# A change to a kernel

A Trainium2 kernel in raw Bass. Each change is traced through the code before it is run; then its result is given, and at the end why.

## The inputs

From the reference program:

~~~python
kernel_name = 'mk_gnn_resnorm_d1_gnn_r16_9d0d69'
_drawn_inputs = setup_inputs
def setup_inputs(seed: int=0):
    np.random.seed(seed)
    _w = jnp.asarray
    def _rec_inputs():
        import jax
        import jax.numpy as jnp
        _gk = jax.random.key(seed)
        x = -0.0003713 + 1 * jax.random.normal(jax.random.fold_in(_gk, 1), (6250, 256), jnp.float32)
        src = jax.random.randint(jax.random.fold_in(_gk, 2), (100000,), 0, 6250, jnp.int32)
        dst = jax.random.randint(jax.random.fold_in(_gk, 3), (100000,), 0, 6250, jnp.int32)
        _o = jnp.argsort(dst, stable=True)
        src = src[_o]
        dst = dst[_o]
        return (x, src, dst)
    x, src, dst = _rec_inputs()
    def _L0_gnn_setup():
        import jax, jax.numpy as jnp
        import numpy as np
        N_NODES = 3125
        def _gcn_layer(h_in, W, b, src, dst, norm_edge, n_nodes):
            h = h_in @ W
            msg = h[src] * norm_edge[:, None]
            agg = jax.ops.segment_sum(msg, dst, num_segments=n_nodes)
            return agg + b
        key = jax.random.key(seed)
        ks = jax.random.split(key, 8)
        n, c_in, c_out = (N_NODES, 256, 256)
        hid = 2 * c_out
        E = 50000
        x = jax.random.normal(ks[0], (n, c_in), dtype=jnp.float32)
        edge_index = jax.random.randint(ks[1], (2, E), 0, n, dtype=jnp.int64)
        def glorot(k, fan_in, fan_out):
            s = jnp.sqrt(6.0 / (fan_in + fan_out)).astype(jnp.float32)
            return jax.random.uniform(k, (fan_in, fan_out), jnp.float32, -s, s)
        return {'x': x, 'edge_index': edge_index, 'W1': glorot(ks[2], c_in, hid), 'b1': jnp.zeros((hid,), jnp.float32), 'W2': glorot(ks[3], hid, hid), 'b2': jnp.zeros((hid,), jnp.float32), 'W3': glorot(ks[4], hid, c_out), 'b3': jnp.zeros((c_out,), jnp.float32)}
    _L0_gnn_all = _L0_gnn_setup()
    _L0_gnn_in = {k: v for k, v in _L0_gnn_all.items() if k in ('W1', 'b1', 'W2', 'b2', 'W3', 'b3')}
    del _L0_gnn_all
    return {'x': x, 'src': src, 'dst': dst, 'L0_gnn_W1': _L0_gnn_in['W1'], 'L0_gnn_b1': _L0_gnn_in['b1'], 'L0_gnn_W2': _L0_gnn_in['W2'], 'L0_gnn_b2': _L0_gnn_in['b2'], 'L0_gnn_W3': _L0_gnn_in['W3'], 'L0_gnn_b3': _L0_gnn_in['b3']}
def setup_inputs(seed=0):
    import zlib
    import numpy as np
    out = dict(_drawn_inputs(seed))
    spreads = {'L0_gnn_b1': (0.0, 0.267), 'L0_gnn_b2': (0.0, 0.1), 'L0_gnn_b3': (0.0, 0.1)}
    factors = {'L0_gnn_W1': 8.0}
    for name, (base, spread) in spreads.items():
        noise = np.random.default_rng([zlib.crc32(name.encode()), seed]).standard_normal(out[name].shape)
        drawn = base * np.exp(spread * noise) if base else spread * noise
        out[name] = jnp.asarray(drawn.astype(out[name].dtype))
    for name, factor in factors.items():
        out[name] = (out[name] * factor).astype(out[name].dtype)
    return out
~~~

## The kernel

This version passes the check below. Parts that the changes do not touch are left out, as marked.

~~~python
from contextlib import ExitStack
import concourse.bass as bass
from concourse import mybir
from concourse.alu_op_type import AluOpType as ALU
F32 = mybir.dt.float32
BF16 = mybir.dt.bfloat16
U8 = mybir.dt.uint8
F32R = mybir.dt.float32r
I32 = mybir.dt.int32
ACT = mybir.ActivationFunctionType
AX = mybir.AxisListType
P = 128
SLOTS = 18
FRONT = 9
# ... lines 15 to 18 left out
ORDER = [*range(0, SURE - 1), *range(SURE, SLOTS), SURE - 1]
# ... lines 20 to 22 left out
SIDE = 4
# ... lines 24 to 26 left out
DENSE_1 = 10
DENSE = 28
QUAD = 4
PARTS = 3
NONE = 255
PAIRS = 8
PIECES = [(0, 13), (13, 25), (25, 37), (37, 49)]
LN_EPS = 1e-5
def gnn_program(nc, x, src, dst, W1, b1, W2, b2, W3, b3, out):
    N, C = x.shape
    E = src.shape[0]
    HID = W1.shape[1]
# ... lines 39 to 48 left out
    KC, KH = C // P, HID // P
# ... lines 50 to 54 left out
    CHUNKS = DENSE * P // (P * QUAD)
    SPAN = P * QUAD // HALF
    PER_HALF = HALF // QUAD
    QUADS = T * QUAD
    GATHER_1 = T - DENSE_1
    PER = 3
    MACRO = GATHER_1 - PER * DENSE_1
# ... lines 62 to 69 left out
    assert CHUNKS * SPAN == 2 * DENSE and T < HALF and (QUAD - 1) * HALF + T <= NONE and DENSE % 2 == 0
    assert COLS > CH + 1 and 2 * PAIRS == PER_HALF and 2 * CHUNKS <= 2 * PAIRS and CHUNKS * P <= COLS
# ... lines 72 to 74 left out
    assert MACRO % 2 and (DENSE - DENSE_1) % 2 == 0 and DENSE_1 % 2 == 0
    ROUND, STARTS = 14, (0, 3, 5, 7, 10, 12)
    ROUNDS = (DENSE - DENSE_1) // len(STARTS)
    assert ROUNDS * len(STARTS) == DENSE - DENSE_1 and ROUNDS * ROUND < T - 6 and len(STARTS) % 2 == 0 and ROUND % 2 == 0
    ctx = ExitStack()
    with ctx:
        def sb(name, shape, dt=F32):
            return ctx.enter_context(nc.sbuf_tensor(name, shape, dt))
        def sem(name):
            return ctx.enter_context(nc.semaphore(name))
# ... lines 85 to 126 left out
        steps = sel[:, :, :].rearrange("p a b -> p (a b)")[:, 0:HALVES * SIDE // 2].bitcast(BF16).rearrange(
            "p (j c) -> p j c", j=HALVES)
        with nc.sbuf_tensor("pairs_r", [P, 2, T, C], F32R) as pairs_r:
# ... lines 130 to 147 left out
        at_l = PER_HALF * QUADS // 2
        hot_j = raw_flat[:, 0:at_l].bitcast(BF16).rearrange("p (k j c) -> p k j c", j=QUADS, c=SIDE)
        hot_l = raw_flat[:, at_l:at_l + PER_HALF * P // 2].bitcast(BF16).rearrange("p (k j c) -> p k j c", j=P, c=SIDE)
# ... lines 151 to 154 left out
        hot_v = [w.bitcast(BF16).rearrange("p (k j c) -> p k j c", j=HALF + HALVES, c=SIDE) for w in work]
# ... lines 156 to 159 left out
        before = big[:, T * C + COLS:T * C + COLS + (T + 1) * RA].rearrange("p (t a) -> p t a", a=RA)
        in_tile = work[1][:, 0:SLOTS * T].rearrange("p (k t) -> p k t", t=T)
        of_tile = work[1][:, SLOTS * T:2 * SLOTS * T].rearrange("p (k t) -> p k t", t=T)
        late_hot = work[1][:, 0:P * SLOTS // 2].bitcast(BF16).rearrange(
            "p (k j) -> p k j", j=P)
        first_hot = work[0][:, 0:P * SLOTS // 2].bitcast(BF16).rearrange(
# ... lines 166 to 168 left out
        j_ids = sb("j_ids", [P, QUADS], I32)
# ... lines 170 to 179 left out
        j_steps = away_flat[:, 0:QUADS * SIDE].rearrange("p (j c) -> p j c", c=SIDE)
        p_steps = away_flat[:, QUADS * SIDE:(QUADS + P) * SIDE].rearrange("p (j c) -> p j c", c=SIDE)
# ... lines 182 to 201 left out
        odd = sb("odd", [1, 2, T])
# ... lines 203 to 207 left out
        keep = sb("keep", [P, SLOTS], I32)
# ... lines 209 to 211 left out
        late = sb("late", [P, P])
# ... lines 213 to 227 left out
        sd = sb("sd", [P, 1])
        rstd = sb("rstd", [P, 1])
        ps_acc = ctx.enter_context(nc.psum_tensor("ps_acc", [P, HID], F32))
        ps_T = ctx.enter_context(nc.psum_tensor("ps_T", [P, HID], F32))
        ps_h = ctx.enter_context(nc.psum_tensor("ps_h", [P, 512], F32))
        ps_o = ctx.enter_context(nc.psum_tensor("ps_o", [P, HID], F32))
        ps_e = [ctx.enter_context(nc.psum_tensor(f"ps_e{i}", [P, 512], F32)) for i in range(2)]
        ps_d = ctx.enter_context(nc.psum_tensor("ps_d", [P, 512], F32))
# ... lines 236 to 246 stand in the diff
        next_in = sem("next_in")
        src_in = sem("src_in")
        dst_float = sem("dst_float")
        src_float = sem("src_float")
        src_turned = sem("src_turned")
        src_kept = sem("src_kept")
        split_i = sem("split_i")
        split_done = sem("split_done")
# ... lines 255 to 323 left out
        key_kept = sem("key_kept")
        hots_ready = sem("hots_ready")
        pair_built = sem("pair_built")
        pair_kept = sem("pair_kept")
# ... lines 328 to 362 left out
        def half_in(o):
            for u, start in enumerate(STARTS):
                if o - start in (0, 1):
                    return u, o - start
        def complete_in(o):
            return STARTS.index(o - 2) if o - 2 in STARTS else None
        PAIRS_OF = [(0, 12), (12, 24), (24, 32), (32, 40), (40, 46), (46, T)]
        def place_of(q, layer_1):
            if layer_1:
                return q + DENSE - DENSE_1 - 1
            return DENSE - 1 if isinstance(q, int) and q == DENSE_1 else q - DENSE_1 - 1
        def in_bytes(j):
            return not DENSE - DENSE_1 - 1 <= j < DENSE - 1
        def nth_window(phase, t, per, w):
            return (phase * T + t) * per + w
# ... lines 378 to 382 left out
        def _(sp):
# ... lines 384 to 422 left out
            def phases(per):
                for phase in range(3):
# ... lines 425 to 429 left out
                    def own_rows(t, n=None, late=True):
                        if n is None:
                            n = nth(phase, t) if per > 1 else nth_of_windows(phase, t)
                        sp.wait_ge(acc_used, n + 1)
                        if per == 1 and late:
                            sp.wait_ge(slots_used, USED * n + 3)
                        sp.dma_start(acc[:, 0:width], table[phase][bass.ds(t * P, P), :]).then_inc(own_in, 16)
                    def store(t, s):
                        sp.wait_ge(made_ready, s + 1)
                        its = made[:, 0:WIDTH[phase + 1]]
                        if phase == 1 and per == 1:
# ... lines 441 to 455 left out
                    def residual(t, n, before):
                        if before is not None:
# ... lines 458 to 464 left out
                    def dense_residual(j, n, before):
                        if before is not None:
# ... lines 467 to 473 left out
                    def rows_and_store(t, s, *pieces, n=None):
                        before = t - 1 if n is None else n - 1
# ... lines 476 to 481 left out
                    def macro(m, of):
                        for b in range(PER):
# ... lines 484 to 491 left out
                            elif isinstance(m, int) and m == DENSE_1 - 1 and b == PER - 1:
# ... lines 493 to 496 left out
                    if phase < 2 and per > 1:
# ... lines 498 to 500 left out
                    elif phase == 0:
# ... lines 502 to 509 left out
                        with sp.Fori(0, DENSE_1 // 2 - 1) as i:
                            for u in range(2):
                                macro(2 * i + u + 1, 1 - u)
                        macro(DENSE_1 - 1, 1)
                        store(tile_of_dense(DENSE_1 - 1), flow_of_last())
                        store(T - 1, T - 1)
                    elif phase == 1:
                        def stores(i, o, first=False):
                            for late, pieces in enumerate(((0, 1), (2, 3))):
                                for was in range(2):
                                    u = complete_in(o - late + ROUND * was)
                                    if u is not None and not (first and was):
                                        q = DENSE_1 + len(STARTS) * (i - was) + u
# ... lines 523 to 541 left out
                    elif per > 1:
# ... lines 543 to 551 left out
                    else:
                        residual(0, P, None)
                        dense_residual(0, P, None)
                        def group(g, last=False):
                            for d in range(DENSE_OF):
# ... lines 557 to 561 left out
                                if d < GROUP:
                                    t = GROUP * g + d
                                    if not (last and d == GROUP - 1):
                                        own_rows(t + 1, late=False)
# ... lines 566 to 571 left out
                if per > 1:
# ... lines 573 to 584 left out
        def _(pool):
            nc.gpsimd.iota(few[:, :], pattern=[[1, P]], base=0, channel_multiplier=0).then_inc(iota_done, 1)
            nc.gpsimd.iota(row_i[:, :], pattern=[[0, 1]], base=0, channel_multiplier=1).then_inc(iota_done, 1)
            nc.gpsimd.iota(mask_i, pattern=[[-HALF, SPAN], [QUAD, P]], base=0, channel_multiplier=-1).then_inc(iota_done, 1)
            nc.gpsimd.iota(late_ids[:, :], pattern=[[1, P]], base=LATE, channel_multiplier=0).then_inc(iota_done, 1)
            nc.gpsimd.iota(j_ids[:, :], pattern=[[1, T], [HALF, QUAD]], base=0, channel_multiplier=0).then_inc(iota_done, 1)
# ... lines 591 to 613 left out
            def window(phase, v, of, need, nodes=T * P, in_parts=False, afresh=False):
# ... lines 615 to 617 left out
                if need is None or afresh:
# ... lines 619 to 628 left out
                for k in range(STAY, SLOTS):
                    if need is None or k < SURE:
# ... lines 631 to 697 left out
        def _(v_):
            v = nc.vector
            done = [0]
            def step(ins):
                done[0] += 1
                ins.then_inc(dve, 1)
# ... lines 704 to 718 left out
            v.tensor_scalar(end_mask, mask_i, -QUAD, None, ALU.is_gt).then_inc(masks_done, 1)
            v.tensor_copy(steps[:, :, :], steps_f[:, 0:HALVES].unsqueeze(2).broadcast_to([P, HALVES, SIDE])).then_inc(steps_done, 1)
            v_.wait_ge(dst_in, 16 * 3)
            v.tensor_copy(dst_f, raw_dst[:, :, :].rearrange("p a b -> p (a b)")).then_inc(dst_float, 1)
            for a in range(RA):
                v_.wait_ge(edge_turned, a + 1)
                v.tensor_copy(dstT[:, a * P:(a + 1) * P], ps_e[a % 2][:, 0:P]).then_inc(edge_kept, 1)
# ... lines 726 to 733 left out
            with v_.Fori(0, HSTEPS) as i:
                for b in range(2):
                    v_.wait_ge(hot_used, 2 * i + b + 1)
                    c0 = (2 * i + b) * HOT
                    def aside(of, wide):
                        return of[:, bass.ds(c0, HOT_DVE)].rearrange("p (k c) -> p k c", c=SIDE).unsqueeze(2).broadcast_to(
                            [P, HOT_DVE // SIDE, wide, SIDE])
                    v.tensor_tensor(hot_v[b][:, :, 0:HALF, :],
                                    steps[:, 0:HALF, :].unsqueeze(1).broadcast_to([P, HOT_DVE // SIDE, HALF, SIDE]),
                                    aside(lo, HALF), ALU.is_equal)
                    v.tensor_tensor(hot_v[b][:, :, HALF:, :],
                                    steps[:, :, :].unsqueeze(1).broadcast_to([P, HOT_DVE // SIDE, HALVES, SIDE]),
# ... lines 746 to 756 left out
            v.tensor_scalar(deg[:, :, :], ps_d[0:HALF, 0:HALVES].rearrange("p (t h) -> p h t", h=2), 1.0, None,
                            ALU.add).then_inc(deg_done, 1)
            step(v.tensor_copy(in_half[:, :], ps_d[0:HALF, 0:HALVES]))
# ... lines 760 to 776 left out
            step(v.tensor_copy(first_f[:, 0, :], ps_acc[:, 0:CHUNKS]))
            step(v.tensor_scalar(first_i[:, :], first_f[:, 0, :], float(P), None, ALU.add))
            v.tensor_scalar(key_rows[:, :], first_i[:, :], 7, None, ALU.arith_shift_right)
            for i, far in enumerate(SHIFTS):
                ins = v.tensor_scalar(bits[:, i, :], first_i[:, :], far, None, ALU.bitwise_and)
            ins.then_inc(key_rows_done, 1)
            def indices(base, of):
                v.tensor_copy(idx[:, of, :], srcT[:, bass.ds(base, SLOTS)]).then_inc(idx_ready, 1)
            def prepare(n, t, base, part, to=sel):
                if not isinstance(n, int) or n > 0:
                    if part == 0:
# ... lines 788 to 790 left out
                k = part * FRONT
                v.scalar_tensor_tensor(to[:, k:k + FRONT, :],
# ... lines 793 to 795 left out
                                       ALU.add, ALU.is_equal).then_inc((front_ready, back_ready)[part], 1)
# ... lines 797 to 801 left out
            for part, ps in enumerate((ps_h, ps_o)):
                ks = slice(part * FRONT, part * FRONT + FRONT)
                ins = v.tensor_tensor(of_tile[:, ks, :], ps[:, 0:FRONT * T].rearrange("p (k t) -> p k t", t=T),
                                      in_tile[:, ks, :], ALU.mult)
            step(ins)
# ... lines 807 to 823 left out
            v.tensor_copy(j_steps[:, :, :], j_ids[:, :].unsqueeze(2).broadcast_to([P, QUADS, SIDE]))
            step(v.tensor_copy(p_steps[:, :, :], few[:, :].unsqueeze(2).broadcast_to([P, P, SIDE])))
# ... lines 826 to 829 left out
            v.tensor_scalar(odd[:, 0, :], moved[:, :], float(STAY), None, ALU.is_lt)
            step(v.tensor_scalar(odd[:, 1, :], moved[:, :], float(SLOTS - 1), None, ALU.is_gt))
            step(v.tensor_reduce(bad[:, 0:1], odd[:, :, :].rearrange("p a b -> p (a b)"), AX.X, ALU.add))
# ... lines 833 to 843 left out
            def early_and_late():
                v.tensor_tensor(late_hot, late_ids[:, :].unsqueeze(1).broadcast_to([P, SLOTS, P]),
                                srcT[:, 0:SLOTS].unsqueeze(2).broadcast_to([P, SLOTS, P]), ALU.is_equal)
                v.tensor_tensor(first_hot, few[:, :].unsqueeze(1).broadcast_to([P, SLOTS, P]),
                                dstT[:, 0:SLOTS].unsqueeze(2).broadcast_to([P, SLOTS, P]), ALU.is_equal).then_inc(late_made, 1)
                v.tensor_scalar(keep[:, :], srcT[:, 0:SLOTS], LATE, None, ALU.is_lt)
                step(v.tensor_scalar(above[:, 0, :], dstT[:, 0:SLOTS], 1, None, ALU.add))
                v.tensor_tensor(early_src[:, :], srcT[:, 0:SLOTS], keep[:, :], ALU.mult)
                step(v.tensor_tensor(above[:, 1, :], above[:, 0, :], keep[:, :], ALU.mult))
                step(v.tensor_scalar(early_dst[:, :], above[:, 1, :], 1, None, ALU.subtract))
            def prepare_early(n, part, to=sel):
                if part == 0:
# ... lines 856 to 858 left out
                k = part * FRONT
                v.tensor_tensor(to[:, k:k + FRONT, :], numbers.unsqueeze(1).broadcast_to([P, FRONT, P]),
                                early_dst[:, k:k + FRONT].unsqueeze(2).broadcast_to([P, FRONT, P]),
                                ALU.is_equal).then_inc((front_ready, back_ready)[part], 1)
            def take_sum(phase, n, tile, first, ps=ps_acc):
                v_.wait_ge(window_done, n + 1)
                if first:
                    v_.wait_ge(own_in, 16 * (tile + 1))
                w = WIDTH[phase]
                v.tensor_tensor(acc[:, 0:w], ps[:, 0:w], acc[:, 0:w], ALU.add).then_inc(sum_taken, 1)
# ... lines 869 to 892 left out
            def add_self(q, j, of):
                v_.wait_ge(pair_kept, 2 * PAIRS * (q + 1) + 2)
                its = (making_bytes if q >= DENSE_1 else making)[of][:, GATHER + j, :]
# ... lines 896 to 924 left out
            def one_hots(i, half_tile):
                v_.wait_ge(pair_built, PAIRS * i + 1)
                at = bass.ds(half_tile * PER_HALF, PER_HALF)
                def aside(of, wide):
                    return of[:, at].rearrange("p (k c) -> p k c", c=SIDE).unsqueeze(2).broadcast_to([P, PER_HALF // SIDE, wide, SIDE])
                v.tensor_tensor(hot_j, j_steps[:, :, :].unsqueeze(1).broadcast_to([P, PER_HALF // SIDE, QUADS, SIDE]),
                                aside(lo, QUADS), ALU.is_equal)
                v.tensor_tensor(hot_l, p_steps[:, :, :].unsqueeze(1).broadcast_to([P, PER_HALF // SIDE, P, SIDE]),
# ... lines 933 to 935 left out
            def one_window():
                def steady(phase, t, odd, hots=None, whole=None, units=None, last=False, in_parts=False, tile=None, next_tile=None, dense=None):
                    n = nth_of_windows(phase, t)
                    t, next_tile = t if tile is None else tile, t + 1 if next_tile is None else next_tile
                    base = base_of(t)
                    next_base = None if last else base_of(next_tile)
                    prepare(n, t, base, 0, sel_parts if in_parts else sel)
                    if whole is not None:
                        add_self(*whole)
                    if hots is not None:
                        one_hots(*hots)
                    if dense is not None:
# ... lines 948 to 954 stand in the diff
                        v.tensor_copy(idx[:, 1 - odd, :], early_src[:, :]).then_inc(idx_ready, 1)
                    prepare(n, t, base, 1, sel_parts if in_parts else sel)
                def to_next(phase):
# ... lines 958 to 964 stand in the diff
                v_.wait_ge(table0_out, 16 * XSTEPS)
                step(v.tensor_copy(x_aside, xs[:, 0:ASIDE, :]))
                steady(0, 1, 1, None, None, X_UNITS[0:2])
# ... lines 968 to 974 stand in the diff
                split_x(X_UNITS[8:9])
                for i in range(2):
                    steady(0, 4 + i, i, None, None, X_UNITS[9 + 6 * i:12 + 6 * i])
                    split_x(X_UNITS[12 + 6 * i:15 + 6 * i])
                steady(0, 6, 0, None, None, X_UNITS[21:24])
                split_x(X_UNITS[24:])
                v_.sem_inc(x_parts, 1)
                v_.wait_ge(key_kept, len(key_banks))
                j = place_of(0, True)
                for part in range(2):
                    steady(0, MACRO - 2 + part, (MACRO + part) % 2, (part, 2 * j + part))
                def macro(m, of, odd, build=True):
                    for b in range(PER):
                        part = b - (PER - 2)
                        hots = (2 * (m + 1) + part, 2 * place_of(m + 1, True) + part) if build and part >= 0 else None
                        steady(0, MACRO + PER * m + b, (MACRO + PER * odd + b) % 2, hots,
                               (m, place_of(m, True), of) if b == 0 else None, last=not build and b == PER - 1, in_parts=True,
                               tile=T - 1 if not build and b == PER - 1 else None,
                               next_tile=T - 1 if not build and b == PER - 2 else None)
                macro(0, 0, 0)
                for i in range(DENSE_1 // 2 - 1):
                    for u in range(2):
                        macro(2 * i + u + 1, 1 - u, 1 - u)
                macro(DENSE_1 - 1, 1, 1, False)
                to_next(0)
                def round_of(i, first=False):
                    for o in range(ROUND):
                        half = half_in(o)
                        hots = complete = None
                        if half is not None:
                            q = DENSE_1 + len(STARTS) * i + half[0]
                            hots = (2 * q + half[1], 2 * place_of(q, False) + half[1])
                        for was in range(2):
                            u = complete_in(o + ROUND * was)
                            if u is not None and not (first and was):
                                q = DENSE_1 + len(STARTS) * (i - was) + u
# ... lines 1011 to 1039 left out
                def behind(g, b, odd, last=False):
                    t = GROUP * g + b + 1
                    steady(2, t, odd, last=last, dense=(g, b))
# ... lines 1043 to 1054 left out
                take_sum(2, n - 1, n - 1, True, ps_sums[(n - 1) % 2])
                finish_gathered(g, GROUP - 1)
                finish_dense(g, DENSE_OF - 1)
            def sweeps():
                def tile_sweep(phase, t, prepared=False):
                    tile = nth(phase, t)
                    def one(w, first, prepared=False):
# ... lines 1062 to 1067 left out
                        take_sum(phase, n, tile, first)
# ... lines 1069 to 1083 left out
        def _(act):
# ... lines 1085 to 1097 left out
            nc.scalar.activation(srcT[:, 0:P], ps_e[0][:, 0:P], ACT.Copy).then_inc(src_kept, 1)
# ... lines 1099 to 1114 left out
            nc.scalar.activation(root[:, :], ps_l[:, 0:T], ACT.Sqrt).then_inc(root_done, 1)
            act.wait_ge(dinv_done, 1)
            act.wait_ge(x_in, 16 * (XSTEPS + 1))
            for g in range(XSTEPS):
                if X_BY[g][0] == 1:
                    for t in range(g * XG, (g + 1) * XG):
                        ins = nc.scalar.activation(xs[:, t, :], xs[:, t, :], ACT.Copy, scale=dinv[:, t:t + 1])
                    ins.then_inc(x_scaled[1], 1)
            for a in range(1, RA):
                act.wait_ge(src_turned, a + 1)
                nc.scalar.activation(srcT[:, a * P:(a + 1) * P], ps_e[a % 2][:, 0:P], ACT.Copy).then_inc(src_kept, 1)
            act.wait_ge(src_dinv_done, 1)
            for k in range(FRONT, SLOTS):
# ... lines 1128 to 1130 left out
                ins = nc.scalar.activation(rows[:, k, 0:C], rows[:, k, 0:C], ACT.Copy, scale=src_dinv[:, k:k + 1])
            ins.then_inc(back_scaled, 1)
            act.sem_inc(acc_used, 1)
            act.sem_inc(pair_kept, 2)
            act.wait_ge(weights_in, 16 * 6)
            def scale(phase, t, n, s, per):
                w = WIDTH[phase]
                act.wait_ge(sum_taken, (n + 1) * per + 1)
# ... lines 1139 to 1148 left out
            def relu_T(ps, bias, m):
                nc.scalar.activation(hT[:, m * P:(m + 1) * P], ps, ACT.Relu,
                                     bias=bias[:, m:m + 1]).then_inc(hT_ready, 1)
            def keep_aggT(s, to, at):
                act.wait_ge(turned, s + 1)
                nc.scalar.activation(to, ps_T[:, at:at + C], ACT.Copy).then_inc(aggT_ready, 1)
# ... lines 1155 to 1158 left out
            def make(phase, t, s, per=1):
                w = WIDTH[phase + 1]
                act.wait_ge(o_done, s + 1)
                if phase == 1 and per == 1:
                    to = whole[:, bass.ds(t, 1), :].rearrange("p a c -> p (a c)")
                else:
                    to = made[:, 0:w]
                    act.wait_ge(made_free, s + 1)
                act.sem_inc(act_step, 1)
                nc.scalar.activation(to, ps_o[:, 0:w], ACT.Copy, scale=dinv[:, bass.ds(t, 1)]).then_inc(made_ready, 1)
            def tile(phase, t, n, s, per, built_half=None):
                scale(phase, t, n, s, per)
# ... lines 1171 to 1181 stand in the diff
                        relu_T(ps_T[:, m * P:(m + 1) * P], b2T, m)
                    keep(PAIRS // 2, PAIRS)
                make(phase, t, s, per)
            def keep_keys():
                for i, bank in enumerate(key_banks):
                    act.wait_ge(key_turned, i + 1)
                    for c in range(min(PAIRS // 2, 2 * CHUNKS - i * PAIRS // 2)):
                        to, at = divmod(i * PAIRS // 2 + c, CHUNKS)
                        ins = nc.scalar.activation((lo, hi)[to][:, at * P:(at + 1) * P], bank[:, c * P:(c + 1) * P], ACT.Copy)
                    ins.then_inc(key_kept, 1)
            def keep_pairs(i, turn, of, part, gs):
                for g in gs:
                    act.wait_ge(pair_built, PAIRS * i + g + 2)
                    if g == 0 and part == 0:
                        act.wait_ge(tile_stored[of], 16 * len(PIECES) * (turn + 1))
# ... lines 1197 to 1204 stand in the diff
                its = blocks[into][:, lo_h:hi_h, :].rearrange("p h d -> p (h d)")
                return its.bitcast(U8)[:, 0:(hi_h - lo_h) * P] if in_bytes(j) else its
            def load_blocks(j, into, piece):
                lo_h, hi_h = PIECES[piece]
                its = built_bytes if in_bytes(j) else built
                act.dma_start(piece_in(j, into, piece), its[j * P:(j + 1) * P, lo_h * P:hi_h * P]).then_inc(blocks_in[into], 16)
            def widen(g, x, more=True):
                d, piece = divmod(x, len(PIECES))
# ... lines 1213 to 1226 left out
            def one_window():
# ... lines 1228 to 1232 left out
                for part in range(2):
                    t = MACRO - 3 + part
                    tile(0, t, t, t, 1, (part, 0, 0, part))
                def first_macro():
                    for b in range(PER):
                        t = MACRO - 1 + b
                        part = b - (PER - 2)
                        tile(0, t, t, t, 1, (2 + part, 0, 1, part) if part >= 0 else None)
                def macro(m, turn, of, build):
                    for b in range(PER):
                        t = MACRO - 1 + PER * m + b
                        s = flow_in(m, b)
                        part = b - (PER - 2)
                        half = (2 * (m + 1) + part, turn, of, part) if build and part >= 0 else None
                        if b == 0:
                            scale(0, t, t, s, 1)
                            scale_dense(m - 1, flow_of_dense(m - 1))
                            keep_aggT(s, aggT[:, 0:C], 0)
                            relus(s)
                            make(0, t, s)
                            keep_aggT(s + 1, aggT_1, C)
# ... lines 1254 to 1269 stand in the diff
                            scale(0, t, t, s, 1)
                            scale_dense(m, s + 1)
                            keep_aggT(s, aggT[:, 0:C], 0)
                            relus(s)
                            keep_aggT(s + 1, aggT_1, C)
                            make(0, t, s)
                            relus(s + 1)
                            make(0, tile_of_dense(m), s + 1)
                first_macro()
                for i in range(DENSE_1 // 2 - 1):
                    for u in range(2):
                        macro(2 * i + u + 1, i + 1, u, True)
                macro(DENSE_1 - 1, None, None, False)
# ... lines 1283 to 1285 left out
                make(0, T - 1, T - 1)
                for i in range(ROUNDS):
                    for o in range(ROUND):
                        t = ROUND * i + o
                        half = half_in(o)
                        if half is not None:
                            u, part = half
                            half = (2 * (DENSE_1 + len(STARTS) * i + u) + part, DENSE_1 // 2 + len(STARTS) // 2 * i + u // 2, u % 2, part)
                        tile(1, t, nth_of_windows(1, t), nth(1, t), 1, half)
                act.wait_ge(tile_stored[1], 16 * len(PIECES) * (DENSE_1 // 2 + 2))
# ... lines 1296 to 1348 left out
        def _(pe):
            mm = nc.tensor.matmul
# ... lines 1351 to 1356 left out
            def turn_edges(of, floated, turned_, kept, blocks):
                pe.wait_ge(floated, 1)
                for a in blocks:
                    if a >= 2:
                        pe.wait_ge(kept, a - 1)
                    nc.tensor.transpose(ps_e[a % 2][:, 0:P], of[:, a * P:(a + 1) * P], ident[:, :]).then_inc(turned_, 1)
# ... lines 1363 to 1366 left out
            mm(ps_d[0:HALF, 0:HALVES], zeros[:, 0:HALF], zeros[:, 0:HALVES], start=True, stop=False, skip_group_check=True)
            with pe.Fori(0, HSTEPS) as i:
                for b in range(2):
                    n = 2 * i + b + 1
                    def add(place, tile):
                        return mm(ps_d[0:HALF, 0:HALVES], place, tile, start=False, stop=False, skip_group_check=True)
                    pe.wait_ge(hot_made_v, n)
                    for c in range(HOT_DVE):
                        add(hot_v[b][:, c // SIDE, 0:HALF, c % SIDE], hot_v[b][:, c // SIDE, HALF:, c % SIDE])
# ... lines 1376 to 1379 left out
            mm(ps_d[0:HALF, 0:HALVES], zeros[:, 0:HALF], zeros[:, 0:HALVES], start=False, stop=True,
               skip_group_check=True).then_inc(deg_done, 1)
            pe.wait_ge(deg_done, 2)
            mm(ps_l[:, 0:T], ident[0:HALF, :], deg[:, 0, :], start=True, stop=False)
            mm(ps_l[:, 0:T], upper[:, :], deg[:, 1, :], start=False, stop=True).then_inc(deg_done, 1)
            def first_rows(to, mask):
                for c in range(CHUNKS):
                    mm(to[:, c:CHUNKS], ones[0:HALF, :], in_chunk[:, 0:CHUNKS - c], start=(c == 0), stop=False,
                       skip_group_check=True)
                for h in range(SPAN):
                    ins = mm(to, mask[:, h, :],
                             in_half[:, 2 * GATHER:HALVES].rearrange("p (c h) -> p h c", h=SPAN)[:, h, :],
                             start=False, stop=(h == SPAN - 1), skip_group_check=True)
                ins.then_inc(firsts_done, 1)
            pe.wait_ge(chunk_sums, 1)
            pe.wait_ge(masks_done, 1)
            first_rows(ps_acc[:, 0:CHUNKS], before_mask)
            pe.wait_ge(here_done, 1)
            pe.wait_ge(dinv_done, 1)
            for k in range(SLOTS):
                ins = mm((ps_h, ps_o)[k // FRONT][:, k % FRONT * T:(k % FRONT + 1) * T], is_here[:, k, :], dinv[:, :],
                         start=True, stop=True)
            ins.then_inc(src_dinv_spread, 1)
# ... lines 1403 to 1405 left out
            mm(ps_T[:, 0:T + 3], ones[:, :], counts[:, :], start=True, stop=True).then_inc(counts_done, 1)
            def add_slot(to, phase, k, first, in_parts, start, stop):
                if in_parts:
                    row = rows_parts[:, k, :] if first is None else first
                    for i in range(PARTS):
                        ins = mm(to[:, 0:C], sel_parts[:, k, :], row[:, i * C:(i + 1) * C], start=start and i == 0,
                                 stop=stop and i == PARTS - 1)
                    return ins
                w = WIDTH[phase]
                return mm(to[:, 0:w], sel[:, k, :], rows_of[phase][:, k, 0:w] if first is None else first,
                          start=start, stop=stop)
            def slots(phase, n, ks, first, need=None, beside=None, ps=None, in_parts=False):
                to = ps_acc if ps is None else ps
                for k in ks:
                    if beside is not None:
# ... lines 1421 to 1424 left out
                    if k == 0:
                        pe.wait_ge(front_ready, n + 1)
                        pe.wait_ge(sum_taken, n + 1 if ps is None else n)
                    if k == FRONT:
                        pe.wait_ge(back_ready, n + 1)
                    if need is not None and k >= SURE:
# ... lines 1431 to 1433 left out
                    ins = add_slot(to, phase, k, first if k == 0 else None, in_parts, k == 0, k == ORDER[-1])
                    if k == 0:
                        ins.then_inc(opened, 1)
                    if k in [s[-1] for s in GROUPS[1:USED + 1]]:
                        ins.then_inc(slots_used, 1)
                    if k == ORDER[-1]:
                        ins.then_inc(window_done, 1)
            def turn(phase, s, of=agg, at=0):
                pe.wait_ge(agg_ready, s + 1)
                for m in range(WIDTH[phase] // P):
                    ins = nc.tensor.transpose(ps_T[:, at + m * P:at + (m + 1) * P], of[:, m * P:(m + 1) * P], ident[:, :])
                ins.then_inc(turned, 1)
            def hidden(s, of=aggT):
                pe.wait_ge(aggT_ready, s + 1)
                for m in range(KH):
                    for k in range(KC):
                        ins = mm(ps_h[:, m * P:(m + 1) * P], w1[:, k, m * P:(m + 1) * P], of[:, k * P:(k + 1) * P],
                                 start=(k == 0), stop=(k == KC - 1))
                ins.then_inc(h_done, 1)
            def product(phase, s):
                w = WIDTH[phase + 1]
                wt = w2 if phase == 0 else w3
                for m in range(KH):
                    pe.wait_ge(hT_ready, KH * s + m + 1)
                    ins = mm(ps_o[:, 0:w], hT[:, m * P:(m + 1) * P], wt[:, m, :], start=(m == 0), stop=(m == KH - 1))
                ins.then_inc(o_done, 1)
            def turn_keys():
                pe.wait_ge(key_ready, 1)
# ... lines 1462 to 1469 stand in the diff
                        ins.then_inc(key_turned, 1)
# ... lines 1471 to 1479 stand in the diff
            def dense(g, d, h, first):
                into = d % 2
                if h == 0:
                    pe.wait_ge(dense_taken, DENSE_OF * g + d + 1)
                for piece, (lo_h, hi_h) in enumerate(PIECES):
                    if lo_h <= h < hi_h:
                        if h == lo_h:
                            pe.wait_ge(widened, len(PIECES) * (DENSE_OF * g + d) + piece + 1)
                        counts_of = ring[piece % 2][:, h - lo_h, :]
                        end = h == hi_h - 1
                if first and d == 0 and h in [t0 for t0, _ in PAIRS_OF]:
                    pe.wait_ge(pairs_ready, [t0 for t0, _ in PAIRS_OF].index(h) + 1)
                ins = mm(ps_dense[into].rearrange("p (i c) -> p i c", i=2), counts_of, pairs_r[:, :, h, :], start=(h == 0), stop=(h == T - 1))
                if end:
                    ins.then_inc(dense_piece, 1)
            def dense_1(k, of, hs):
                for h in hs:
# ... lines 1497 to 1500 left out
                    for i in range(PARTS):
                        ins = mm(ps_dense_1, making[of][:, h, :], parts[:, h, i, :], start=(h == 0 and i == 0),
                                 stop=(h == T - 1 and i == PARTS - 1))
                    if h == T - 1:
                        ins.then_inc(dense_1_done, 1)
            def one_window():
                def steady(phase, t, places, beside=None, s=None, ps=None, in_parts=False, afresh=False, tile=None):
                    n = nth_of_windows(phase, t)
                    if s is None:
                        s = nth(phase, t - 1)
                    need = pe.value_load(need_i[0:1, bass.ds(t if tile is None else tile, 1)], min_val=0, max_val=99)
                    if afresh:
                        first = rows_parts[:, 0, :]
                    else:
                        at = pe.value_load(slot0_i[0:1, bass.ds(t, 1)], min_val=0, max_val=SLOTS - 1)
# ... lines 1516 to 1521 stand in the diff
                    slots(phase, n, ORDER[at_turn:at_hidden], None, need, beside, ps, in_parts)
                    if phase == 0:
                        hidden(s)
                    slots(phase, n, ORDER[at_hidden:at_product], None, need, beside, ps, in_parts)
# ... lines 1526 to 1536 stand in the diff
                        u = SLOTS * b + ORDER.index(k)
                        n = SLOTS * GROUP
                        for at in range(u * DENSE_OF * T // n, (u + 1) * DENSE_OF * T // n):
                            d, h = divmod(at, T)
                            dense(g, d, h, first)
                    return beside
                def first_window(phase, beside=None):
                    n = nth_of_windows(phase, 0)
                    ps = ps_sums[n % 2]
                    slots(phase, n, ORDER[:-1], rows_of[phase][:, 0, 0:WIDTH[phase]], None, beside, ps)
                    if phase == 1:
                        pe.wait_ge(made_ready, nth(phase, 0))
                    else:
                        pe.wait_ge(late_ready, 1)
                    mm(ps[:, 0:WIDTH[phase]], late[:, :], made[:, 0:WIDTH[phase]], start=False, stop=False)
                    slots(phase, n, ORDER[-1:], None, None, beside, ps)
                PLACES = [(5, 9, 12), (5, 9, SLOTS)]
# ... lines 1554 to 1560 stand in the diff
                turn_keys()
                for t in range(4, MACRO - 2):
                    steady(0, t, PLACES[0])
                for part in range(2):
                    steady(0, MACRO - 2 + part, PLACES[0], building(part))
                DENSE_CUTS, LAST_CUTS = [0, 11, 29, T], [0, 18, T, T]
                def macro(m, of, builds=True):
                    first = isinstance(m, int) and m == 0
                    for b in range(PER):
                        lo_h, hi_h = (DENSE_CUTS if builds else LAST_CUTS)[b:b + 2]
                        final = not builds and b == PER - 1
                        start = SLOTS // 2 if b == 0 else 0
                        places = (2, 4, 7) if final else (7, 10, 13) if b == 1 and not first else PLACES[0]
                        s = None if first else flow_in(m, b)
                        def beside(k):
                            at = ORDER.index(k)
                            if not first and b == 0 and at == 11:
                                turn(0, s + 1, agg_1, C)
                            if not first and b == 0 and at == 14:
                                hidden(s + 1, aggT_1)
# ... lines 1581 to 1588 stand in the diff
                                hidden(s + 1, aggT_1)
                            if final and at == 12:
                                product(0, s + 1)
                            if at >= start:
                                n, wide = hi_h - lo_h, SLOTS - start
                                dense_1(m, of, range(lo_h + (at - start) * n // wide, lo_h + (at - start + 1) * n // wide))
                        steady(0, MACRO + PER * m + b, places, beside, s, in_parts=True, afresh=first and b == 0 or final,
                               tile=T - 1 if final else None)
                macro(0, 0)
                for m in range(1, DENSE_1 - 1):
                    macro(m, m % 2)
                macro(DENSE_1 - 1, 1, False)
                turn(0, T - 1)
                hidden(T - 1)
                product(0, T - 1)
                first_window(1)
                for i in range(ROUNDS):
# ... lines 1606 to 1612 stand in the diff
                    steady(1, t, LAST_PLACES[1] if t == T - 1 else PLACES[1], ps=ps_sums[(WINDOWS[1] + t) % 2])
                turn(1, nth(1, T - 1))
                product(1, nth(1, T - 1))
                def window_of(g, b, odd, first=False):
                    steady(2, GROUP * g + b, LAST_PLACES[2], with_dense(g, b, first), ps=ps_sums[odd])
                first_window(2, with_dense(0, 0, True))
                for b in range(1, GROUP):
                    window_of(0, b, (WINDOWS[2] + b) % 2, True)
# ... lines 1621 to 1662 left out
~~~

## The check

Each version is built for the chip and then run in the instruction-level simulator with its race detector on. The run must end, and the outputs must be finite and agree with the reference within bounds. A version can fail by a data race, a semaphore race, a deadlock, NaN or inf, wrong values, a read of memory that it has not written, or a refusal by the build. The simulator fills memory that was never written with NaN and refuses most reads of bytes that still belong to an earlier tile. The race detector takes semaphore waits and drains, with what follows from them, as order. Queue order serves between TensorE's matmuls and transposes, except in the row-tile case below; on another engine it does not order a compute instruction's write after an earlier compute instruction's read, whatever the distance. It also counts as data races, when nothing orders them, two engines on one PSUM bank and 32-partition quadrant, reads included; two matmuls from different row tiles of one tiling mode into one bank and quadrant; and two Pool instructions in which different Q7 cores both read or both write the same 16 partitions, the cores being counted from each operand's start partition. A wait on an engine's compute instruction covers its earlier compute instructions. Most reads of SBUF or PSUM bytes last written under another tensor's name are refused, padding included.

## Change 1, to the kernel above

~~~diff
--- before.py
+++ after.py
@@ -236,11 +236,13 @@
         ps_l = ctx.enter_context(nc.psum_tensor("ps_l", [P, 512], F32))
         assert KH == 4
         numbers = ps_e[1][:, 0:P]
-        key_banks = [ps_e[0], ps_l, ps_e[0], ps_l]
-        built_banks = [ps_e[0], ps_l]
+        key_banks = [ps_e[0]] * 4
+        built_banks = [[ps_e[0]], [ps_e[0], ps_l]]
+        BUILD_AT = [range(1, 2 * PAIRS, 2), range(1, PAIRS + 1)]
         ps_x = ps_d[:, :].rearrange("p (t c) -> p t c", c=C)
         ps_dense_1 = ps_d[:, 0:C]
         ps_sums = [ps_acc, ps_d]
+        ps_first = [ps_acc, ps_l]
         ps_dense = [ps_T[:, :], ps_h[:, :]]
         cleared = sem("cleared")
         dst_in = sem("dst_in")
@@ -948,7 +950,7 @@
                         finish_dense(*dense)
                     if units is not None:
                         split_x(units)
-                    take_sum(phase, n - 1, n - 1, True, ps_sums[1 - odd] if phase > 0 else ps_acc)
+                    take_sum(phase, n - 1, n - 1, True, ps_sums[1 - odd] if phase > 0 else ps_first[(n - 1) % 2])
                     if not last:
                         indices(next_base, 1 - odd)
                     elif phase < 2:
@@ -958,7 +960,7 @@
                     n = nth_of_windows(phase + 1, 0)
                     base = base_of(1)
                     prepare_early(n, 0)
-                    take_sum(phase, n - 1, n - 1, True, ps_sums[(n - 1) % 2] if phase > 0 else ps_acc)
+                    take_sum(phase, n - 1, n - 1, True, (ps_sums if phase > 0 else ps_first)[(n - 1) % 2])
                     indices(base, 1 - WINDOWS[phase + 1] % 2)
                     prepare_early(n, 1)
                 indices(base_of(1), 1)
@@ -968,7 +970,7 @@
                 early_and_late()
                 steady(0, 2, 0, None, None, X_UNITS[2:5])
                 v_.wait_ge(late_summed, 1)
-                v.tensor_copy(late[:, :], ps_l[:, 0:P])
+                v.tensor_copy(late[:, :], ps_e[0][:, 0:P])
                 shift_words()
                 steady(0, 3, 1, None, None, X_UNITS[5:8])
                 make_keys()
@@ -1171,11 +1173,15 @@
                 def keep(*gs):
                     if built_half is not None:
                         keep_pairs(*built_half, range(*gs))
-                keep(0, PAIRS // 2)
+                keep(0, 4)
                 if phase == 0:
                     keep_aggT(s, aggT[:, 0:C], 0)
-                    keep(PAIRS // 2, PAIRS)
+                    keep(4, 6)
                     relus(s)
+                    keep(6, 7)
+                    make(phase, t, s, per)
+                    keep(7, PAIRS)
+                    return
                 else:
                     act.wait_ge(turned, s + 1)
                     for m in range(KH):
@@ -1197,8 +1203,9 @@
                         act.sem_inc(act_step, 1)
                     at = part * HALF + 2 * QUAD * g
                     to = making_bytes[of] if i >= 2 * DENSE_1 else making[of]
+                    banks = built_banks[1 if i >= 2 * DENSE_1 else 0]
                     nc.scalar.activation(to[:, :, at:at + 2 * QUAD].rearrange("p h (b d) -> p h b d", b=2),
-                                         built_banks[g % 2][:, 0:2 * QUADS].rearrange("p (b h d) -> p h b d", b=2, d=QUAD),
+                                         banks[g % len(banks)][:, 0:2 * QUADS].rearrange("p (b h d) -> p h b d", b=2, d=QUAD),
                                          ACT.Copy).then_inc(pair_kept, 1)
             def piece_in(j, into, piece):
                 lo_h, hi_h = PIECES[piece]
@@ -1254,16 +1261,18 @@
                             relus(s + 1)
                         elif b == 1:
                             scale(0, t, t, s, 1)
-                            if half is not None:
-                                keep_pairs(*half, range(0, 2))
+                            def keep(*gs):
+                                if half is not None:
+                                    keep_pairs(*half, range(*gs))
+                            keep(0, 1)
                             make(0, tile_of_dense(m - 1), flow_of_dense(m - 1))
-                            if half is not None:
-                                keep_pairs(*half, range(2, PAIRS - 2))
+                            keep(1, 4)
                             keep_aggT(s, aggT[:, 0:C], 0)
-                            if half is not None:
-                                keep_pairs(*half, range(PAIRS - 2, PAIRS))
+                            keep(4, 6)
                             relus(s)
+                            keep(6, 7)
                             make(0, t, s)
+                            keep(7, PAIRS)
                         elif build:
                             tile(0, t, t, s, 1, half)
                         else:
@@ -1462,8 +1471,8 @@
                 for i in range(2 * CHUNKS):
                     bank, at = divmod(i, PAIRS // 2)
                     of, c = divmod(i, CHUNKS)
-                    if at == 0 and bank >= 2:
-                        pe.wait_ge(key_kept, bank - 1)
+                    if at == 0 and bank >= 1:
+                        pe.wait_ge(key_kept, bank)
                     ins = nc.tensor.transpose(key_banks[bank][:, at * P:(at + 1) * P],
                                               key_f[:, c, :] if of == 0 else kw_f[:, c, P:2 * P], ident[:, :])
                     if at == PAIRS // 2 - 1 or i == 2 * CHUNKS - 1:
@@ -1471,9 +1480,10 @@
             def build(i, g):
                 if g == 0:
                     pe.wait_ge(hots_ready, i + 1)
-                pe.wait_ge(pair_kept, PAIRS * i + g + 1)
+                banks = built_banks[1 if i >= 2 * DENSE_1 else 0]
+                pe.wait_ge(pair_kept, PAIRS * i + g + 3 - len(banks))
                 for b in range(2):
-                    ins = mm(built_banks[g % 2][:, b * QUADS:(b + 1) * QUADS], hot_l[:, (2 * g + b) // SIDE, :, (2 * g + b) % SIDE],
+                    ins = mm(banks[g % len(banks)][:, b * QUADS:(b + 1) * QUADS], hot_l[:, (2 * g + b) // SIDE, :, (2 * g + b) % SIDE],
                              hot_j[:, (2 * g + b) // SIDE, :, (2 * g + b) % SIDE],
                              start=True, stop=True)
                 ins.then_inc(pair_built, 1)
@@ -1516,6 +1526,8 @@
                         its = rows_parts if in_parts else rows_of[phase][:, :, 0:WIDTH[phase]]
                         first = its[:, bass.ds(at, 1), :].rearrange("p a w -> p (a w)")
                     at_turn, at_hidden, at_product = places
+                    if phase == 0:
+                        ps = ps_first[n % 2]
                     slots(phase, n, ORDER[0:at_turn], first, None, beside, ps, in_parts)
                     if phase < 2:
                         turn(phase, s)
@@ -1526,11 +1538,11 @@
                     if phase < 2:
                         product(phase, s)
                     slots(phase, n, ORDER[at_product:], None, need, beside, ps, in_parts)
-                def building(i, start=1):
+                def building(i, phase=0):
                     def beside(k):
                         at = ORDER.index(k)
-                        if start <= at < start + PAIRS:
-                            build(i, at - start)
+                        if at in BUILD_AT[phase]:
+                            build(i, BUILD_AT[phase].index(at))
                     return beside
                 def with_dense(g, b, first=False):
                     def beside(k):
@@ -1554,7 +1566,7 @@
                 steady(0, 1, PLACES[0])
                 pe.wait_ge(late_made, 1)
                 for k in range(SLOTS):
-                    ins = mm(ps_l[:, 0:P], late_hot[:, k, :], first_hot[:, k, :], start=(k == 0), stop=(k == SLOTS - 1))
+                    ins = mm(ps_e[0][:, 0:P], late_hot[:, k, :], first_hot[:, k, :], start=(k == 0), stop=(k == SLOTS - 1))
                 ins.then_inc(late_summed, 1)
                 steady(0, 2, PLACES[0])
                 steady(0, 3, PLACES[0])
@@ -1581,8 +1593,8 @@
                             if not first and b == 1 and at == 2:
                                 product(0, flow_of_dense(m - 1))
                             part = b - (PER - 2)
-                            if builds and part >= 0 and 1 <= at <= PAIRS:
-                                build(2 * (m + 1) + part, at - 1)
+                            if builds and part >= 0:
+                                building(2 * (m + 1) + part)(k)
                             if final and at == 5:
                                 turn(0, s + 1, agg_1, C)
                             if final and at == 8:
@@ -1606,7 +1618,7 @@
                     for o in range(ROUND):
                         half = half_in(o)
                         steady(1, ROUND * i + o + 1, PLACES[1],
-                               building(2 * (DENSE_1 + len(STARTS) * i + half[0]) + half[1]) if half is not None else None,
+                               building(2 * (DENSE_1 + len(STARTS) * i + half[0]) + half[1], 1) if half is not None else None,
                                ps=ps_sums[(WINDOWS[1] + o + 1) % 2])
                 left = ROUND * ROUNDS + 1
                 for t in range(left, T):
~~~

### Trace

1. The diff, in order.
- Tables: `key_banks` is four times `ps_e[0]`, `built_banks` holds one bank in layer 1 and two later, and `BUILD_AT` and `ps_first = [ps_acc, ps_l]` are new.
- Vector `steady` and `to_next`: phase 0 sums are read from `ps_first[(n - 1) % 2]`.
- Vector `late` is copied from `ps_e[0]`.
- Scalar `tile`: phase 0 order is keep 0-3, aggT, keep 4-5, relus, keep 6, make, keep 7, return.
- `keep_pairs` chooses `banks[g % len(banks)]`.
- Scalar `macro`, b == 1: a new interleave.
- `turn_keys`: waits `key_kept >= bank` from bank 1.
- `build`: waits `PAIRS * i + g + 3 - len(banks)`.
- Tensor `steady`: phase 0 sets `ps = ps_first[n % 2]`.
- `building` gains a phase. The late matmul moves to `ps_e[0]`. The macro and phase 1 calls follow.

2. Constants. T = 49, DENSE_1 = 10, GATHER_1 = 39, MACRO = 9, CHUNKS = 7, PAIRS = 8. Phase 0 has windows 0 to 38 (9 + 27 + 2 = 38). The phase 0 loops on Tensor and Vector are Python loops, so `n % 2` is a Python int. The eight PSUM tensors are unchanged.

3. Do writer and reader agree on the bank? `steady(0, 1)` on Tensor writes `ps_l`. The Vector `steady(0, 2)` reads `ps_first[1]`, the same. Middle: window 20 is written to `ps_acc`, and `steady(0, 21)` reads `ps_first[0]`. Last: window 38 is written to `ps_acc`, and `to_next(0)` has n = 39 and reads `ps_first[0]`. The call for window 0 is not printed; the default of both `slots` and `take_sum` is `ps_acc`, which is `ps_first[0]`. The banks agree.

4. Is the weaker start wait enough? With `ps` set, `slots` waits `sum_taken >= n` rather than n + 1. Scalar `scale` waits `(n + 1) * per + 1` for sum n, so the count starts from a seed of 1. Hence n means that sums 0 to n - 2 are taken. Window 2 waits for 2, so sum 0 has left `ps_acc`. Window 20 waits for 20, so sum 18 is taken. Window 3 waits for 3, so sum 1 has left `ps_l`. `take_sum` waits `window_done, n + 1`, so a read never overlaps its own window. The same-bank pairs are ordered both ways.

5. Who used `ps_l` before window 1? Its T columns go to the Sqrt on Scalar, with `root_done`, then `dinv_done`, which Tensor waits for before the `is_here` matmuls. That orders the read. Any other unprinted reader cannot be judged. Matmul k == 0 has start, so the bank's written-bits are cleared over the quadrants, as the Trainium skill's PSUM page describes. `late`, keys and layer 1 builds have all left `ps_l`, so no other group opens there.

6. `late` in `ps_e[0]`. Could Scalar still be reading the last transposed edge block there? Those `srcT` copies precede the first `scale` on Scalar. `steady(0, 1)` contains `hidden(0)`, which waits `aggT_ready`, an increment by a later Scalar instruction, before the late matmuls. A wait on an engine's compute instruction covers its earlier compute instructions. The Vector copy waits `late_summed`. The next writer, `turn_keys`, waits `key_ready`, which follows the copy on Vector. `numbers` is in `ps_e[1]`, another bank. Columns 0 to 127 are written before they are read.

7. Keys in one bank. 14 transposes give groups 0-3, 4-7, 8-11, 12-13. Group 1 waits `key_kept >= 1`, group 2 waits 2, group 3 waits 3. Scalar waits `key_turned i + 1` and increments `key_kept` once per group; no seed is implied, since Vector waits exactly for 4. Group 3 is not needed for `key_kept` 3, so no cycle arises. Write and read alternate in strict turns.

8. Build waits. The seed of `pair_kept` is 2. In layer 1, build x = 8i + g waits x + 2, so builds 0 to x - 1 are kept: correct for one bank. In phase 1 the wait is x + 1, for two banks. The transition is the suspicious place: build 160 (i = 20) uses `ps_e[0]` and waits only 161, so 159, also in `ps_e[0]`, is not covered by that wait. Build 159 belongs to m = 8, b = 2, window 35. Scalar keeps it at the end of tile 34. Before phase 1 Tensor passes the turns and hiddens of macro 9 and `hidden(T - 1)`, waiting for later Scalar instructions. That covers the read of 159. Build 161 writes `ps_l`, whose last sum is 37; window 39 waited `sum_taken` 39, so it is taken.

9. Can an ordinary phase 0 window deadlock? Tensor with places (5, 9, 12): g0 at 1, g1 at 3, turn, g2 at 5, g3 at 7, hidden, g4 at 9, g5 at 11, product, g6 at 13, g7 at 15. Scalar: keep 0-3, aggT, keep 4-5, relus, keep 6, make, keep 7. Hidden needs aggT, which needs keep 3, already built at 7. Product needs relus, which need keep 5, built at 11. Build 7 needs keep 6, ahead of make. Tile 6 pairs with window 7, and its sum 6 needs no part of window 7's builds. Vector `one_hots` runs before `take_sum` and waits only for the previous half's last build, at 15. That build needs Scalar's keep 6 alone. No cycle.

10. Macro b == 1, with places (7, 10, 13). Tensor: g0 at 1, dense product at 2, g1 at 3, g2 at 5, turn, g3 at 7, g4 at 9, hidden, g5 at 11, product, g6 at 13, g7 at 15. Scalar: keep 0, dense make, keep 1-3, aggT, keep 4-5, relus, keep 6, make, keep 7. Does g2 at 5 lean newly on `made_free`? It waits for keep 1, behind the dense make. Formerly g4 at 5 waited for keep 2, behind the same make, so the position at which Tensor depends on the store is equal. The product of s waits for relus behind the dense make, so `ps_o` is not overwritten early. For the last macro `half` is None and `builds` is False.

11. Does delaying keep 7 behind make block `add_self`? It waits for all kept. Make needs the product at 12 and an earlier store. The printed store waits are for `made_ready`; the row loads wait for the earlier scale and slots of the current window, which Tensor can finish since build 7 needs only keep 6. The exact SP order of the macro is left out, so this closes only as far as the printed lines reach.

12. Other paths. `return` in `tile` skips only the `make` already called. Phase 1 keeps 0-3 and 4-7, and `BUILD_AT[1]` is positions 1 to 8, as before. Sweeps use defaults in `take_sum` and no build half. `BUILD_AT[0]` has eight entries, `index` gives 0 to 7, so each pair is built once.

13. Weighing. No value changes and every bank handover has a wait. The riskiest access is build 160 on `ps_e[0]`, closed by `hidden(T - 1)` with its `aggT_ready` wait; next comes window n on `ps_first[n % 2]`, closed by `sum_taken >= n`. Remaining doubt lies in SP order and unprinted readers of `ps_l`. The forecast is a pass.

Verdict before the run: it passes the check (chance of passing: 86 in 100).

### Result

The version passed the check.

## Why change 1 passed

A near version failed with a data race:

~~~text
PsumBankConflict: PSUM bank conflict (core 0): PE WRITE(ps_d) and the earlier DVE READ(ps_d) both use PSUM bank 6, partitions 0-31, and nothing orders them: the earlier instruction is DVE instruction #197 and engine PE is only synchronized with DVE instructions through #193.
Prior Instruction I-3865 : DVE TensorTensor wait:S[dve]>=74 out=[dt.bfloat16@big_set+24320:[[50176, 128], [768, 2], [1, 256]]] in=[dt.float32@ps_d_set:[[512, 128], [1, 512]], dt.bfloat16@big_set+24064:[[50176, 128], [768, 2], [1, 256]]] op=AluOpType.subtract  update:S[dve]++1
[cut]
~~~

From that version to this one:

~~~diff
--- before.py
+++ after.py
@@ -237,5 +237,5 @@
         assert KH == 4
         numbers = ps_e[1][:, 0:P]
-        key_banks = [ps_e[0], ps_d, ps_e[0], ps_d]
+        key_banks = [ps_e[0]] * 4
         built_banks = [[ps_e[0]], [ps_e[0], ps_l]]
         BUILD_AT = [range(1, 2 * PAIRS, 2), range(1, PAIRS + 1)]
@@ -1472,6 +1472,6 @@
                     bank, at = divmod(i, PAIRS // 2)
                     of, c = divmod(i, CHUNKS)
-                    if at == 0 and bank >= 2:
-                        pe.wait_ge(key_kept, bank - 1)
+                    if at == 0 and bank >= 1:
+                        pe.wait_ge(key_kept, bank)
                     ins = nc.tensor.transpose(key_banks[bank][:, at * P:(at + 1) * P],
                                               key_f[:, c, :] if of == 0 else kw_f[:, c, P:2 * P], ident[:, :])
~~~

The easiest place to break was the bank that holds the turned keys. Phase 0 sums now alternate over `ps_first = [ps_acc, ps_l]`, so `ps_l` is no longer free for them. The near version put groups 1 and 3 in `ps_d`, which `ps_x` views. Its message names a PE write of `ps_d` against DVE instruction #197, a subtract that reads it, with PE synchronized only through #193. Nothing orders that pair, and the message gives the rule: one bank, partitions 0-31, two engines, no order. The read is likely one of `split_x(X_UNITS[8:9])`, issued after `make_keys()`; its body and the increment of `key_ready` are left out.

This version uses `[ps_e[0]] * 4`, so no key transpose touches `ps_d`. The price is strict turns: `if at == 0 and bank >= 1: pe.wait_ge(key_kept, bank)`. Groups 1, 2 and 3 wait until 1, 2 and 3 groups have been copied out.

The sums hold by `pe.wait_ge(sum_taken, n + 1 if ps is None else n)`. With the seed of 1 that `scale` implies, value n means sums 0 to n - 2 have left, so the bank of window n is free. The first kernel kept the odd key groups in `ps_l`, while all phase 0 sums stayed in `ps_acc`.

The trace in hindsight. The forecast was right. Step 7 decided the key bank: groups of 4, 4, 4 and 2 transposes, each after the first waiting for the copy before it. Steps 4 and 8 recount correctly: window 39 at value 39 has sums 0 to 37 taken, and build 160 at value 161 has builds 0 to 158 kept, with 159 covered through `hidden(T - 1)`. The trace did not consider `ps_d` and its `ps_x` readers, the hazard that the near version met. Steps 5, 6 and 11 rested partly on left-out lines: other readers of `ps_l`, the increment of `key_ready`, and the order of the stores. The pass settles those doubts for the simulator's check; a run on the chip is not run.

To carry over. When a PSUM bank takes on a new role and its former users are moved, list every reader of the bank they move to, views such as `ps_x` included, and check that the writer's wait covers the last of those reads.
